# A change to a kernel

A Trainium2 kernel in raw Bass. Each change is traced through the code before it is run; then its result is given, and at the end why.

## The inputs

From the reference program:

~~~python
kernel_name = 'mk_xattn_seq_d2_seqx_r8_09d013'
~~~

The reference program's inputs, by name, type and shape:

~~~text
x: float32 [128, 64, 128]
ctx_1024: float32 [128, 64, 128]
mask_BxS2_bf1: bool [128, 64]
mask_BxSxS_ik0: int32 [128, 64, 64]
mask_BxSxS2_if1: int32 [128, 64, 64]
L0_xattn_Wq: float32 [128, 1024]
L0_xattn_Wk: float32 [128, 1024]
L0_xattn_Wv: float32 [128, 1024]
L0_xattn_Wo: float32 [1024, 128]
L0_xattn_ln_gamma: float32 [128]
L0_xattn_ln_beta: float32 [128]
L1_xattn_norm1_w: float32 [128]
L1_xattn_norm2_w: float32 [128]
L1_xattn_norm3_w: float32 [128]
L1_xattn_sa_wq: float32 [128, 128]
L1_xattn_sa_wk: float32 [128, 128]
L1_xattn_sa_wv: float32 [128, 128]
L1_xattn_sa_wo: float32 [128, 128]
L1_xattn_ca_wq: float32 [128, 128]
L1_xattn_ca_wk: float32 [128, 128]
L1_xattn_ca_wv: float32 [128, 128]
L1_xattn_ca_wo: float32 [128, 128]
L1_xattn_gate_w: float32 [8, 128]
L1_xattn_exp_w1: float32 [8, 512, 128]
L1_xattn_exp_w2: float32 [8, 128, 512]
L1_xattn_sh_w1: float32 [512, 128]
L1_xattn_sh_w2: float32 [128, 512]
~~~

## The kernel

This version passes the check below. Parts that the changes do not touch are left out, as marked.

~~~python
import numpy as np
import concourse.bass as bass
from concourse import mybir
from contextlib import ExitStack
F32 = mybir.dt.float32
BF16 = mybir.dt.bfloat16
I32 = mybir.dt.int32
U8 = mybir.dt.uint8
ALU = mybir.AluOpType
ACT = mybir.ActivationFunctionType
AX = mybir.AxisListType
P = 128
S = 64
TILES = 4
G = TILES * P
B = G // S
H = 16
D0 = 64
D1 = 8
NC0 = H * D0 // P
E = 8
NE = E + 1
# ... lines 23 to 50 stand in the diff
        count = {"LD": 2, "QK": 1, "V": 2, "QV": 3, "B0": 1, "LG": 1, "UP": HC}.get(s[0], 0)
        for part_of in range(count):
            uses[(s, part_of)] = f"proj{n % 2}"
            n += 1
        if s[0] in ("W", "XN", "ON"):
            uses[(s, 0)] = "work"
# ... lines 57 to 61 left out
BANK_OF = bank_uses()
def build(nc, x, ctx, m0, m1, m2, wq, wk, wv, wo, gamma, beta, norms, l1w, gw, w1, w2, cos, sin, ident,
          headmask, countdown, out):
    groups = x.shape[0] // G
    xg = x.rearrange("(g t p) d -> g p t d", t=TILES, p=P)
# ... lines 67 to 71 left out
    with ExitStack() as stack:
        def sb(name, shape, dt=F32):
            return stack.enter_context(nc.sbuf_tensor(name, shape, dt))
        def sem(name):
            return stack.enter_context(nc.semaphore(name))
# ... lines 77 to 80 left out
        w1_s, w2_s = sb("w1_s", [P, NE * HC, P]), sb("w2_s", [P, NE * HC, P])
        gamma_s, beta_s = sb("gamma_s", [P, P]), sb("beta_s", [P, P])
        norms_s = sb("norms_s", [P, 3])
        cos_s, sin_s = sb("cos_s", [P, S]), sb("sin_s", [P, S])
        ident_s, ident_b = sb("ident_s", [P, P]), sb("ident_b", [P, P], BF16)
        headmask_s = sb("headmask_s", [P, H // 2])
        countdown_s = sb("countdown_s", [P, E])
        halves = sb("halves", [P, 1])
        x_s, c_s = sb("x_s", [P, TILES, P]), sb("c_s", [P, TILES, P])
# ... lines 90 to 96 stand in the diff
        prob = sb("prob", [P, 2, H * S])
        probT = sb("probT", [P, NC0, P])
        attT = sb("attT", [P, NC0, P])
        rowmax, rowsum, rowinv = sb("rowmax", [P, H]), sb("rowsum", [P, H]), sb("rowinv", [P, H])
        nT = sb("nT", [P, G])
        q1 = sb("q1", [P, G])
        k1 = sb("k1", [P, B, H // 2, S])
        v1 = sb("v1", [P, TILES, 2, NC0, 2, D1 + 1])
        inv1 = sb("inv1", [P, H])
        o1, o1T = sb("o1", [P, P]), sb("o1T", [P, P])
        h = sb("h", [P, TILES, P])
        xn = sb("xn", [P, 2, P])
        square, total = sb("square", [P, P]), sb("total", [P, 1])
        var0, rstd0 = sb("var0", [P, TILES]), sb("rstd0", [P, TILES])
# ... lines 111 to 117 stand in the diff
        eq, key = sb("eq", [P, TILES, E]), sb("key", [P, TILES, E])
        first, second, lg2, gates = (sb(n, [P, TILES, E]) for n in ("first", "second", "lg2", "gates"))
        top1, top2, keymax, gap, e2, den, g1, g2 = (
            sb(n, [P, TILES]) for n in ("top1", "top2", "keymax", "gap", "e2", "den", "g1", "g2"))
        proj = stack.enter_context(nc.psum_tensor("proj", [P, 2, 512], F32))
        score = stack.enter_context(nc.psum_tensor("score", [P, 2, 512], F32))
        turn = stack.enter_context(nc.psum_tensor("turn", [P, 2, 512], F32))
        down = stack.enter_context(nc.psum_tensor("down", [P, 512], F32))
        work = stack.enter_context(nc.psum_tensor("work", [P, 512], F32))
        def pj(step, n):
            return proj[:, int(BANK_OF[(step, n)][-1]), :]
        per = {}
        def counted(name, n):
            s = sem(name)
            per[name] = (s, n)
            return name
        for name, n in (
            ("pe_xc", 2), ("pe_qk", 2 * NC0), ("pe_v", TILES), ("pe_s", 3 * TILES), ("pe_pt", 6 * TILES),
            ("pe_pv0", 2 * TILES), ("pe_pv1", 2 * TILES), ("pe_on", 2 * TILES), ("pe_w", 3 * TILES),
# ... lines 137 to 147 stand in the diff
            counted(name, n)
        s_w0, s_wv, s_w1, s_w2, s_l1 = sem("load_wqk"), sem("load_wv"), sem("load_w1"), sem("load_w2"), sem("load_l1")
        s_tab = sem("load_tables")
        s_x, s_c, s_m = sem("load_x"), sem("load_ctx"), sem("load_masks")
        s_move = [sem("partners_moved0"), sem("partners_moved1")]
        s_out = sem("stored")
        s_init, s_idb = sem("buffers_initialised"), sem("identity_bf16")
        s_chainA, s_chainB = sem("vector_chain_a"), sem("vector_chain_b")
        def after(eng, name, it, n):
            s, k = per[name]
            eng.wait_ge(s, it * k + (n + 1))
        def done(ins, name):
# ... lines 160 to 206 stand in the diff
            sp.dma_start(cos_s[:], cos).then_inc(s_tab, 16)
            sp.dma_start(sin_s[:], sin).then_inc(s_tab, 16)
            sp.dma_start(ident_s[:], ident).then_inc(s_tab, 16)
            sp.dma_start(headmask_s[:], headmask).then_inc(s_tab, 16)
            sp.dma_start(countdown_s[:], countdown).then_inc(s_tab, 16)
            sp.dma_start(gamma_s[:], gamma.partition_broadcast(P)).then_inc(s_tab, 16)
            sp.dma_start(beta_s[:], beta.partition_broadcast(P)).then_inc(s_tab, 16)
            sp.dma_start(norms_s[:], norms).then_inc(s_tab, 16)
            def iteration(ia, first):
                def released(name, n):
                    if not first:
                        after(sp, name, ia - 1, n)
                released("pe_xc", 1)
                sp.dma_start(c_s[:], cg[ia]).then_inc(s_c, 16)
                released("dve_w", TILES - 1)
                sp.dma_start(x_s[:], xg[ia]).then_inc(s_x, 16)
                for b in range(2):
                    sp.dma_start(m0_s[b * S:(b + 1) * S], m0g[ia, b].partition_broadcast(S)).then_inc(s_m, 16)
                sp.dma_start(m1_s[:], m1g[ia]).then_inc(s_m, 16)
                sp.dma_start(m2_s[:], m2g[ia]).then_inc(s_m, 16)
                if first:
                    sp.dma_start(wq_s[:], wq).then_inc(s_w0, 16)
                    sp.dma_start(wk_s[:], wk).then_inc(s_w0, 16)
                    sp.dma_start(wv_s[:], wv).then_inc(s_wv, 16)
                    sp.dma_start(wo_s[:], wo).then_inc(s_wv, 16)
                    sp.dma_start(l1w_s[:], l1w).then_inc(s_l1, 16)
                    sp.dma_start(gw_s[:], gw).then_inc(s_l1, 16)
                    sp.dma_start(w1_s[:], w1).then_inc(s_w1, 16)
                    sp.dma_start(w2_s[:], w2).then_inc(s_w2, 16)
                for pair in range(NC0):
                    after(sp, "dve_sin", ia, 2 * pair + 1)
                    r = pair % 2
                    for quad in range(4):
                        to = quad ^ 1
                        sp.dma_start(part_m[32 * to:32 * to + 32, r], part_s[32 * quad:32 * quad + 32, r])\
                          .then_inc(s_move[r], 16)
# ... lines 243 to 247 left out
        def _(pool):
            nc.gpsimd.memset(halves[:], -0.5).then_inc(s_init, 1)
            nc.gpsimd.memset(v0[:], 0.0).then_inc(s_init, 1)
            nc.gpsimd.memset(v1[:], 0.0).then_inc(s_init, 1)
            pool.wait_ge(s_init, 3)
# ... lines 253 to 264 stand in the diff
                    elif kind == "PT" and step[1] == 0:
                        t = step[2]
                        after(pool, "dve_inv", ia, t)
                        pr = prob[:, t % 2].rearrange("p (h k) -> p h k", h=H)
                        done(nc.gpsimd.tensor_tensor(pr, pr, rowinv[:].unsqueeze(2).to_broadcast([P, H, S]), ALU.mult),
                             "pool_norm")
                    elif kind == "W":
                        a, t = step[1:]
                        if a == 0:
                            after(pool, "dve_var0", ia, t)
                            done(nc.gpsimd.tensor_tensor(rstd0[:, t:t + 1], var0[:, t:t + 1], halves[:], ALU.pow), "pool_rstd0")
                        else:
                            after(pool, "dve_var1", ia, TILES * a + t)
                            done(nc.gpsimd.tensor_tensor(rstd1[:, a, t:t + 1], var1[:, a, t:t + 1], halves[:], ALU.pow),
                                 "pool_rstd1")
                    elif kind == "LN":
                        t = step[1]
                        after(pool, "dve_var1", ia, t)
                        done(nc.gpsimd.tensor_tensor(rstd1[:, 0, t:t + 1], var1[:, 0, t:t + 1], halves[:], ALU.pow),
                             "pool_rstd1")
                    elif kind == "B0":
                        pass
                    elif kind == "DN":
                        e = step[1]
                        after(pool, "dve_wt", ib, e)
                        if e == 0:
                            if not is_zero(ib):
                                pool.wait_ge(s_out, ib * 16)
# ... lines 293 to 320 stand in the diff
                        for b in range(2):
                            for cc in range(2):
# ... lines 323 to 328 stand in the diff
                        done(nc.scalar.activation(prob[:, t % 2], prob[:, t % 2], ACT.Exp,
                                                  scale=float((D1 if a else D0) ** -0.5)), "act_exp")
                    elif kind == "PT":
                        a, t = step[1:]
                        for half in range(2):
                            after(act, "pe_pt", ia, 2 * (TILES * a + t) + half)
                            done(nc.scalar.copy(probT[:, 4 * half:4 * half + 4], turn[:, half, :]), "act_pt")
                    elif kind == "PV" and step[1] == 0:
                        t = step[2]
                        for half in range(2):
# ... lines 339 to 357 stand in the diff
                            for cc in range(2):
                                ins = nc.scalar.copy(v1[cc * S:(cc + 1) * S, :, b, :, cc, 0:D1],
                                                     src[b * S:(b + 1) * S, :, :, cc])
                        done(ins, "act_v1")
# ... lines 362 to 365 left out
                    elif kind == "B0":
                        after(act, "pe_h3", ib, 0)
                        done(nc.scalar.mul(hn3T[:], pj(step, 0), norms_s[:, 2:3]), "act_h3")
                    elif kind == "LG":
                        after(act, "dve_gap", ib, 0)
                        done(nc.scalar.activation(e2[:], gap[:], ACT.Exp), "act_e2")
                    elif kind == "UP":
# ... lines 373 to 394 stand in the diff
                    links[which] += 1
                    ins.then_inc(s, 1)
                    dve.wait_ge(s, it * k + links[which])
                def mean_square(src, dst, a, t):
                    link(nc.vector.tensor_tensor_reduce(out=square[:], in0=src, in1=src, scale=1.0, scalar=0.0,
                                                        op0=ALU.mult, op1=ALU.add, accum_out=total[:]))
                    done(nc.vector.tensor_scalar(dst, total[:], 1.0 / P, 1e-5, ALU.mult, ALU.add), "dve_var1")
# ... lines 402 to 426 stand in the diff
                        a, t = step[1:]
                        after(dve, "pe_s", ia, TILES * a + t)
                        sc = score[:].rearrange("p n (h k) -> p (n h) k", k=S)
                        pr = prob[:, t % 2].rearrange("p (h k) -> p h k", h=H)
# ... lines 431 to 437 stand in the diff
                        if a == 0:
                            after(dve, "act_exp", ia, t)
                            link(nc.vector.tensor_reduce(rowsum[:], pr, AX.X, ALU.add))
# ... lines 441 to 443 left out
                    elif kind == "W":
                        a, t = step[1:]
# ... lines 446 to 452 stand in the diff
                            done(nc.vector.tensor_tensor(ht, x_s[:, t], work[:, 0:P], ALU.add), "dve_w")
                            after(dve, "dve_w", ia, t)
                            link(nc.vector.tensor_reduce(total[:], ht, AX.X, ALU.add))
                            link(nc.vector.tensor_scalar(mean0[:], total[:], 1.0 / P, None, ALU.mult))
                            link(nc.vector.tensor_scalar(ht, ht, mean0[:], None, ALU.subtract))
                            link(nc.vector.tensor_tensor_reduce(out=square[:], in0=ht, in1=ht, scale=1.0, scalar=0.0,
                                                                op0=ALU.mult, op1=ALU.add, accum_out=total[:]))
                            done(nc.vector.tensor_scalar(var0[:, t:t + 1], total[:], 1.0 / P, 1e-3, ALU.mult, ALU.add),
                                 "dve_var0")
                        else:
                            done(nc.vector.tensor_tensor(ht, ht, work[:, 0:P], ALU.add), "dve_w")
                            after(dve, "dve_w", ia, TILES * a + t)
                            mean_square(ht, var1[:, a, t:t + 1], a, t)
                    elif kind == "LN":
                        t = step[1]
                        ht = h[:, t]
# ... lines 469 to 474 left out
                    elif kind == "RN":
# ... lines 476 to 478 left out
                            after(dve, "pe_xn", ia, TILES * (a - 1) + t - 2)
                        done(nc.vector.tensor_scalar(xn[:, t % 2], h[:, t], rstd1[:, a - 1, t:t + 1], None, ALU.mult),
                             "dve_xn")
                    elif kind == "QV":
# ... lines 483 to 489 stand in the diff
                        a, t = step[1:]
                        after(dve, "pe_pv1", ia, TILES * (a - 1) + t)
                        o = turn[:, 0, 0:H * (D1 + 1)].rearrange("p (h d) -> p h d", h=H)
                        link(nc.vector.reciprocal(inv1[:], o[:, :, D1]))
# ... lines 494 to 497 left out
                    elif kind == "B0":
                        after(dve, "pool_rstd1", ib, 3 * TILES - 1)
                        for t in range(TILES):
                            ins = nc.vector.tensor_scalar(hn3[:, t], h[:, t], rstd1[:, 2, t:t + 1], None, ALU.mult)
                        done(ins, "dve_hn3")
                    elif kind == "LG":
# ... lines 504 to 507 left out
                        done(nc.vector.tensor_copy(lg[:], pj(step, 0)[:, 0:TILES * E].rearrange("p (t e) -> p t e", e=E)), "dve_lg")
                        after(dve, "dve_lg", ib, 0)
                        for src, top, pick in ((lg, top1, first_of["first"]), (lg2, top2, first_of["second"])):
                            link(nc.vector.tensor_reduce(top[:], src[:], AX.X, ALU.max), "B")
                            link(nc.vector.tensor_tensor(eq[:], src[:], wide(top), ALU.is_equal), "B")
                            link(nc.vector.tensor_tensor(key[:], eq[:], cd, ALU.mult), "B")
                            link(nc.vector.tensor_reduce(keymax[:], key[:], AX.X, ALU.max), "B")
                            link(nc.vector.tensor_tensor(pick[:], key[:], wide(keymax), ALU.is_equal), "B")
                            if src is lg:
                                link(nc.vector.tensor_scalar(lg2[:], pick[:], -BIG, None, ALU.mult), "B")
                                link(nc.vector.tensor_tensor(lg2[:], lg2[:], lg[:], ALU.add), "B")
                        done(nc.vector.tensor_tensor(gap[:], top2[:], top1[:], ALU.subtract), "dve_gap")
# ... lines 520 to 529 stand in the diff
                        if e >= 2:
# ... lines 531 to 562 stand in the diff
                            done(ins, "pe_xc")
                    elif kind == "QK":
# ... lines 565 to 578 stand in the diff
                            ins = nc.tensor.matmul(pj(step, n), cT[:, t * P:(t + 1) * P], wv_s[:, n * 512:(n + 1) * 512],
                                                   start=True, stop=True)
                        done(ins, "pe_v")
                    elif kind == "S":
# ... lines 583 to 599 stand in the diff
                        ts = t * P
                        if a == 0:
                            for c in range(NC0):
                                for hp in range(2):
                                    for b in range(2):
                                        rows = slice(hp * D0, hp * D0 + D0)
                                        tok = slice(ts + b * S, ts + b * S + S)
                                        ins = nc.tensor.matmul(score[b * S:(b + 1) * S, hp, c * S:(c + 1) * S],
                                                               qk[rows, c, tok], qk[rows, NC0 + c, tok],
                                                               start=False, stop=True, skip_group_check=True)
                        else:
                            for b in range(2):
                                for hp in range(2):
                                    rows = slice(hp * 64, hp * 64 + 64)
                                    ins = nc.tensor.matmul(score[b * S:(b + 1) * S, hp], q1[rows, ts + b * S:ts + b * S + S],
# ... lines 615 to 617 left out
                    elif kind == "PT":
# ... lines 619 to 623 left out
                        for half in range(2):
                            free(half)
                            for j in range(4):
                                jj = 4 * half + j
                                ins = nc.tensor.transpose(turn[:, half, j * P:(j + 1) * P],
                                                          prob[:, t % 2, jj * P:(jj + 1) * P], ident_s[:])
                            done(ins, "pe_pt")
                    elif kind == "PV":
# ... lines 632 to 636 left out
                        if a == 0:
                            for half in range(2):
                                free(half)
                                after(pe, "act_pt", ia, 2 * (TILES * a + t) + half)
                                for j in range(4):
                                    for b in range(2):
                                        jj = 4 * half + j
                                        ins = nc.tensor.matmul(turn[:, half, j * P + b * S:j * P + (b + 1) * S],
# ... lines 645 to 647 left out
                        else:
                            free(0)
                            after(pe, "act_pt", ia, 2 * (TILES * a + t) + 1)
                            for j in range(NC0):
                                for b in range(2):
                                    w = 2 * (D1 + 1)
                                    ins = nc.tensor.matmul(turn[b * S:(b + 1) * S, 0, j * w:(j + 1) * w],
# ... lines 655 to 657 left out
                    elif kind == "W":
                        a, t = step[1:]
                        free()
                        if a == 0:
                            after(pe, "act_ot", ia, 2 * t + 1)
                            for j in range(NC0):
                                ins = nc.tensor.matmul(work[:, 0:P], attT[:, j], wo_s[:, j], start=j == 0, stop=j == NC0 - 1)
                        else:
                            after(pe, "act_on", ia, TILES * (a - 1) + t)
                            ins = nc.tensor.matmul(work[:, 0:P], o1T[:], l1w_s[:, 4 * (a - 1) + 3], start=True, stop=True)
                        done(ins, "pe_w")
                    elif kind == "XN":
# ... lines 670 to 672 left out
                        done(nc.tensor.transpose(work[:, 0:P], xn[:, t % 2], ident_s[:]), "pe_xn")
                    elif kind == "ON":
                        a, t = step[1:]
                        free()
                        after(pe, "dve_on", ia, TILES * (a - 1) + t)
# ... lines 678 to 687 stand in the diff
                        done(nc.tensor.matmul(pj(step, 1), l1w_s[:, 4 * (a - 1) + 1], src[:], start=True, stop=True), "pe_qv")
                        free(2)
                        for t in range(TILES):
                            ins = nc.tensor.matmul(pj(step, 2)[:, t * P:(t + 1) * P], src[:, t * P:(t + 1) * P],
                                                   l1w_s[:, 4 * (a - 1) + 2], start=True, stop=True)
                        done(ins, "pe_qv")
                    elif kind == "B0":
                        free()
                        after(pe, "dve_hn3", ib, 0)
                        for t in range(TILES):
                            ins = nc.tensor.transpose(pj(step, 0)[:, t * P:(t + 1) * P], hn3[:, t], ident_s[:])
                        done(ins, "pe_h3")
                    elif kind == "LG":
                        free()
                        after(pe, "act_h3", ib, 0)
                        for t in range(TILES):
                            ins = nc.tensor.matmul(pj(step, 0)[:, t * E:(t + 1) * E], hn3T[:, t * P:(t + 1) * P], gw_s[:],
                                                   start=True, stop=True)
                        done(ins, "pe_lg")
                    elif kind == "UP":
# ... lines 708 to 710 left out
                        for c in range(HC):
                            free(c)
                            done(nc.tensor.matmul(pj(step, c), w1_s[:, HC * e + c], hn3T[:], start=True, stop=True), "pe_up")
                    elif kind == "DN":
                        e = step[1]
                        if e == 0:
                            pe.wait_ge(s_w2, 16)
                            if not is_zero(ib):
# ... lines 719 to 735 stand in the diff
    c = np.ascontiguousarray
    def rope_columns(w):
        return c(w.reshape(P, 2, NC0, D0 // 2, 2).transpose(0, 2, 1, 4, 3).reshape(P, NC0, P))
# ... lines 739 to 772 left out
~~~

## The check

Each version is built for the chip and then run in the instruction-level simulator with its race detector on. The run must end, and the outputs must be finite and agree with the reference within bounds. A version can fail by a data race, a semaphore race, a deadlock, NaN or inf, wrong values, a read of memory that it has not written, or a refusal by the build. The simulator fills memory that was never written with NaN and refuses most reads of bytes that still belong to an earlier tile.

## Change 1, to the kernel above

~~~diff
--- before.py
+++ after.py
@@ -23,28 +23,28 @@
 HC = 4
 MASKED = -float(2.0 ** 100)
 BIG = 3.0e38
+DVE_HEADS = 5
 def schedule():
     text = """
-    MB LD QK0 QK1 QK2 QK3 QK4 QK5 QK6 QK7 QK8 B0 QK9 QK10 QK11 LG QK12 QK13 QK14 QK15 V0 V1 S0.0
-    UP0 PT0.0 S0.1 DN0 PV0.0 V2 UP1 PT0.1 W0.0 S0.2 PV0.1 LN0 V3 DN1 PT0.2 W0.1 RN1.0 S0.3 PV0.2 LN1
-    UP2 PT0.3 W0.2 RN1.1 XN1.0 PV0.3 LN2 DN2 W0.3 XN1.1 RN1.2 LN3 UP3 XN1.2 RN1.3 XN1.3 DN3 QV1
-    S1.0 UP4 PT1.0 S1.1 DN4 PV1.0 PT1.1 ON1.0 S1.2 PV1.1 W1.0 PT1.2 ON1.1 S1.3 PV1.2 W1.1 RN2.0
-    UP5 PT1.3 ON1.2 PV1.3 W1.2 RN2.1 XN2.0 DN5 ON1.3 XN2.1 RN2.2 W1.3 UP6 XN2.2 RN2.3 XN2.3 DN6 QV2
-    S2.0 UP7 PT2.0 S2.1 DN7 PV2.0 PT2.1 ON2.0 S2.2 PV2.1 W2.0 PT2.2 ON2.1 S2.3 PV2.2 W2.1
-    UP8 PT2.3 ON2.2 PV2.3 W2.2 DN8 ON2.3 W2.3 ST
+    V0 S0.0 V1 B0 S0.1 LG UP0 PT0.0 DN0 PV0.0 S0.2 UP1 PT0.1 W0.0 V2 DN1 PV0.1 LN0 S0.3 PT0.2 W0.1 RN1.0
+    V3 UP2 PV0.2 LN1 XN1.0 LD PT0.3 DN2 W0.2 RN1.1 PV0.3 LN2 UP3 XN1.1 RN1.2 W0.3 DN3 XN1.2 LN3 QK0 QK1
+    RN1.3 QK2 XN1.3 QK3 QV1 UP4 S1.0 DN4 QK4 S1.1 PT1.0 UP5 PV1.0 QK5 S1.2 PT1.1 ON1.0 DN5 PV1.1 QK6 W1.0
+    S1.3 PT1.2 ON1.1 RN2.0 UP6 PV1.2 QK7 W1.1 XN2.0 PT1.3 ON1.2 RN2.1 DN6 PV1.3 W1.2 XN2.1 QK8 ON1.3 RN2.2
+    QK9 W1.3 XN2.2 QK10 RN2.3 QK11 XN2.3 QK12 QV2 UP7 S2.0 DN7 QK13 S2.1 PT2.0 UP8 PV2.0 QK14 S2.2 PT2.1
+    ON2.0 PV2.1 QK15 W2.0 S2.3 PT2.2 ON2.1 MB PV2.2 W2.1 PT2.3 ON2.2 DN8 PV2.3 W2.2 ON2.3 ST W2.3
     """
     steps = []
     for word in text.split():
-        kind = word.rstrip("0123456789.")
         kind = word[:2] if word[:2] in ("MB", "LD", "QK", "B0", "LG", "UP", "DN", "PT", "PV", "LN", "RN", "XN",
                                         "QV", "ON", "ST") else word[0]
         rest = "" if kind == "B0" else word[len(kind):]
         steps.append((kind,) + tuple(int(v) for v in rest.split(".") if v))
     return steps
 SCHEDULE = schedule()
-STAGE_B = ("B0", "LG", "UP", "DN", "ST")
-def part(with_a, with_b):
-    return [s for s in SCHEDULE if (with_b if s[0] in STAGE_B else with_a)]
+def stage(step):
+    return {"B0": "B", "LG": "B", "UP": "B", "DN": "B", "ST": "B", "MB": "C", "LD": "C", "QK": "C"}.get(step[0], "A")
+def part(stages):
+    return [s for s in SCHEDULE if stage(s) in stages]
 def bank_uses():
     uses, n = {}, 0
     for s in SCHEDULE:
@@ -90,7 +90,7 @@
         m0_s = sb("m0_s", [P, TILES, S], U8)
         m1_s, m2_s = sb("m1_s", [P, TILES, S], I32), sb("m2_s", [P, TILES, S], I32)
         bias = sb("bias", [P, 3, TILES, S], BF16)
-        xT, cT = sb("xT", [P, G]), sb("cT", [P, G])
+        xT, cT, cT1 = sb("xT", [P, G]), sb("cT", [P, G]), sb("cT1", [P, G])
         qk = sb("qk", [P, 2 * NC0, G])
         part_s, part_m = sb("part_s", [P, 2, 2, G]), sb("part_m", [P, 2, 2, G])
         v0 = sb("v0", [P, 2, 2, NC0, 2, D0])
@@ -111,7 +111,7 @@
         var1, rstd1 = sb("var1", [P, 3, TILES]), sb("rstd1", [P, 3, TILES])
         mean0 = sb("mean0", [P, 1])
         hn3, hn3T = sb("hn3", [P, TILES, P]), sb("hn3T", [P, G])
-        hid = sb("hid", [P, HC, G])
+        hid, tanh = sb("hid", [P, HC, G]), sb("tanh", [P, 2, G])
         acc = sb("acc", [P, TILES, P])
         weighted = sb("weighted", [P, 2, TILES, P])
         lg = sb("lg", [P, TILES, E])
@@ -137,11 +137,11 @@
             ("pe_xn", 2 * TILES), ("pe_qv", 6), ("pe_h3", 1), ("pe_lg", 1), ("pe_up", NE * HC), ("pe_dn", NE),
             ("act_xc", 2), ("act_v", TILES), ("act_exp", 3 * TILES), ("act_pt", 6 * TILES), ("act_ot", 2 * TILES),
             ("act_on", 2 * TILES), ("act_xn", 2 * TILES), ("act_q1", 2), ("act_v1", 2), ("act_h3", 1),
-            ("act_e2", 1), ("act_hid", NE * HC),
+            ("act_e2", 1), ("act_tanh", NE * HC), ("act_cT1", 1), ("act_k1", 2),
             ("dve_bias", 3), ("dve_cos", 2 * NC0), ("dve_sin", 2 * NC0), ("dve_sub", 3 * TILES),
             ("dve_inv", TILES), ("dve_k1", 2), ("dve_on", 2 * TILES), ("dve_w", 3 * TILES),
             ("dve_var0", TILES), ("dve_var1", 3 * TILES), ("dve_ln", TILES), ("dve_xn", 2 * TILES), ("dve_hn3", 1),
-            ("dve_lg", 1), ("dve_gap", 1), ("dve_gates", 1), ("dve_wt", NE),
+            ("dve_lg", 1), ("dve_hid", NE * HC), ("dve_gap", 1), ("dve_gates", 1), ("dve_wt", NE),
             ("pool_qk", 2 * NC0), ("pool_norm", TILES), ("pool_rstd0", TILES), ("pool_rstd1", 3 * TILES),
             ("pool_acc", NE),
         ):
@@ -160,47 +160,48 @@
             ins.then_inc(per[name][0], 1)
         def is_zero(it):
             return isinstance(it, int) and it == 0
-        def reader(step, n):
+        def readers(step, n):
             kind = step[0]
             if kind == "LD":
-                return "act_xc", n
+                return [("act_xc", n)]
             if kind == "QK":
-                return "dve_sin", step[1]
+                return [("dve_sin", step[1])]
             if kind == "V":
-                return "act_v", step[1]
+                return [("act_v", step[1])]
             if kind == "QV":
-                return (("act_q1", step[1] - 1), ("dve_k1", step[1] - 1), ("act_v1", step[1] - 1))[n]
+                g = step[1] - 1
+                return ([("act_q1", g)], [("dve_k1", g), ("act_k1", g)], [("act_v1", g)])[n]
             if kind == "B0":
-                return "act_h3", 0
+                return [("act_h3", 0)]
             if kind == "LG":
-                return "dve_lg", 0
+                return [("dve_lg", 0)]
             if kind == "UP":
-                return "act_hid", HC * step[1] + n
+                return [("dve_hid", HC * step[1] + n)]
             if kind == "W":
-                return "dve_w", TILES * step[1] + step[2]
+                return [("dve_w", TILES * step[1] + step[2])]
             if kind == "XN":
-                return "act_xn", TILES * (step[1] - 1) + step[2]
+                return [("act_xn", TILES * (step[1] - 1) + step[2])]
             if kind == "ON":
-                return "act_on", TILES * (step[1] - 1) + step[2]
+                return [("act_on", TILES * (step[1] - 1) + step[2])]
             if kind == "PT":
-                return "act_pt", 2 * (TILES * step[1] + step[2]) + n
+                return [("act_pt", 2 * (TILES * step[1] + step[2]) + n)]
             if kind == "PV":
-                return ("act_ot", 2 * step[2] + n) if step[1] == 0 else ("dve_on", TILES * (step[1] - 1) + step[2])
-        def bank_free(pe, steps, step, n, ia, ib):
+                return [("act_ot", 2 * step[2] + n) if step[1] == 0 else ("dve_on", TILES * (step[1] - 1) + step[2])]
+        def bank_free(pe, steps, step, n, of):
             bank = BANK_OF[(step, n)]
             uses = [(s, m) for s in steps for m in range(HC) if BANK_OF.get((s, m)) == bank]
             at = uses.index((step, n))
             if at:
                 s, m = uses[at - 1]
-                name, k = reader(s, m)
-                after(pe, name, ib if s[0] in STAGE_B else ia, k)
+                for name, k in readers(s, m):
+                    after(pe, name, of[stage(s)], k)
                 return
-            all_uses = [(s, m) for s in SCHEDULE for m in range(HC) if BANK_OF.get((s, m)) == bank]
-            for in_b, it in ((False, ia), (True, ib)):
-                mine = [(s, m) for s, m in all_uses if (s[0] in STAGE_B) == in_b]
-                if mine and it is not None and not is_zero(it):
-                    sm, count = per[reader(*mine[-1])[0]]
-                    pe.wait_ge(sm, it * count)
+            for st in "ABC":
+                mine = [(s, m) for s in SCHEDULE for m in range(HC) if BANK_OF.get((s, m)) == bank and stage(s) == st]
+                if mine and not is_zero(of[st]):
+                    for name, _ in readers(*mine[-1]):
+                        sm, count = per[name]
+                        pe.wait_ge(sm, of[st] * count)
         block = stack.enter_context(nc.Block())
         @block.sync
         def _(sp):
@@ -253,12 +254,12 @@
             for cc in range(2):
                 nc.gpsimd.memset(v1[cc * S:(cc + 1) * S, :, :, :, cc, D1:D1 + 1], 1.0).then_inc(s_init, 1)
             pool.wait_ge(s_init, 5)
-            def iteration(ia, ib, steps, first):
+            def iteration(ia, ib, ic, steps):
                 for step in steps:
                     kind = step[0]
                     if kind == "QK" and step[1] % 2:
                         pair = step[1] // 2
-                        pool.wait_ge(s_move[pair % 2], 64 * (pair // 2 + 1) + ia * (64 * NC0 // 2))
+                        pool.wait_ge(s_move[pair % 2], 64 * (pair // 2 + 1) + ic * (64 * NC0 // 2))
                         for c in range(2):
                             n = 2 * pair + c
                             done(nc.gpsimd.tensor_tensor(qk[:, n], qk[:, n], part_m[:, pair % 2, c], ALU.add), "pool_qk")
@@ -293,28 +294,32 @@
                         else:
                             after(pool, "pool_acc", ib, e - 1)
                         done(nc.gpsimd.tensor_tensor(acc[:], acc[:] if e else h[:], weighted[:, e % 2], ALU.add), "pool_acc")
-            iteration(0, None, part(True, False), True)
-            iteration(1, 0, part(True, True), False)
-            with pool.Fori(2, groups) as i:
-                iteration(i, i - 1, part(True, True), False)
-            iteration(None, groups - 1, part(False, True), False)
+            iteration(0, 0, 0, part("C"))
+            iteration(0, 0, 1, part("AC"))
+            iteration(1, 0, 2, part("ABC"))
+            with pool.Fori(2, groups - 1) as i:
+                iteration(i, i - 1, i + 1, part("ABC"))
+            iteration(groups - 1, groups - 2, groups, part("AB"))
+            iteration(groups, groups - 1, groups, part("B"))
         @block.scalar
         def _(act):
-            def iteration(ia, ib, steps, first):
+            def iteration(ia, ib, ic, steps):
                 for step in steps:
                     kind = step[0]
                     if kind == "LD":
+                        if not is_zero(ic):
+                            after(act, "pe_v", ic - 1, TILES - 1)
                         for n, dst in enumerate((xT, cT)):
-                            after(act, "pe_xc", ia, n)
+                            after(act, "pe_xc", ic, n)
                             done(nc.scalar.copy(dst[:], pj(step, n)), "act_xc")
                     elif kind == "V":
                         t = step[1]
                         after(act, "pe_v", ia, t)
-                        if first and t == 0:
+                        if is_zero(ia) and t == 0:
                             act.wait_ge(s_init, 5)
                         if t >= 2:
                             after(act, "pe_pv0", ia, 2 * (t - 2) + 1)
-                        elif not first:
+                        elif not is_zero(ia):
                             after(act, "pe_pv0", ia - 1, 2 * (t + 2) + 1)
                         n0, n1 = (int(BANK_OF[(step, n)][-1]) for n in range(2))
                         assert (n0, n1) == (0, 1)
@@ -323,6 +328,11 @@
                                 src = proj[b * S:(b + 1) * S].rearrange("p n (j c d) -> p (n j) c d", c=2, d=D0)[:, :, cc]
                                 ins = nc.scalar.copy(v0[cc * S:(cc + 1) * S, t % 2, b, :, cc], src)
                         done(ins, "act_v")
+                        if t == 0:
+                            if not is_zero(ia):
+                                after(act, "pe_qv", ia - 1, 5)
+                            after(act, "act_xc", ia, 1)
+                            done(nc.scalar.copy(cT1[:], cT[:]), "act_cT1")
                     elif kind == "S":
                         a, t = step[1:]
                         after(act, "dve_sub", ia, TILES * a + t)
@@ -339,19 +349,23 @@
                             after(act, "pe_pv0", ia, 2 * t + half)
                             if t:
                                 after(act, "pe_w", ia, t - 1)
-                            elif not first:
+                            elif not is_zero(ia):
                                 after(act, "pe_w", ia - 1, TILES - 1)
                             done(nc.scalar.copy(attT[:, 4 * half:4 * half + 4], turn[:, half, :]), "act_ot")
                     elif kind == "XN":
                         a, t = step[1:]
                         after(act, "pe_xn", ia, TILES * (a - 1) + t)
-                        if first and a == 1 and t == 0:
+                        if is_zero(ia) and a == 1 and t == 0:
                             act.wait_ge(s_tab, 8 * 16)
                         done(nc.scalar.mul(nT[:, t * P:(t + 1) * P], work[:, 0:P], norms_s[:, a - 1:a]), "act_xn")
                     elif kind == "QV":
                         a = step[1]
                         after(act, "pe_qv", ia, 3 * (a - 1))
                         done(nc.scalar.copy(q1[:], pj(step, 0)), "act_q1")
+                        after(act, "pe_qv", ia, 3 * (a - 1) + 1)
+                        for hh in range(DVE_HEADS, H // 2):
+                            ins = nc.scalar.mul(k1[:, :, hh], pj(step, 1).rearrange("p (b s) -> p b s", b=B), headmask_s[:, hh:hh + 1])
+                        done(ins, "act_k1")
                         after(act, "pe_qv", ia, 3 * (a - 1) + 2)
                         src = pj(step, 2).rearrange("p (t j c d) -> p t j c d", t=TILES, c=2, d=D1)
                         for b in range(2):
@@ -373,22 +387,28 @@
                         e = step[1]
                         for c in range(HC):
                             after(act, "pe_up", ib, HC * e + c)
-                            done(nc.scalar.activation(hid[:, c], pj(step, c), ACT.Silu), "act_hid")
+                            if HC * e + c >= 2:
+                                after(act, "dve_hid", ib, HC * e + c - 2)
+                            elif not is_zero(ib):
+                                after(act, "dve_hid", ib - 1, HC * NE + c - 2)
+                            done(nc.scalar.activation(tanh[:, c % 2], pj(step, c), ACT.Tanh, scale=0.5), "act_tanh")
                     elif kind == "ST":
                         after(act, "pool_acc", ib, NE - 1)
                         act.dma_start(og[ib], acc[:]).then_inc(s_out, 16)
-            iteration(0, None, part(True, False), True)
-            iteration(1, 0, part(True, True), False)
-            with act.Fori(2, groups) as i:
-                iteration(i, i - 1, part(True, True), False)
-            iteration(None, groups - 1, part(False, True), False)
+            iteration(0, 0, 0, part("C"))
+            iteration(0, 0, 1, part("AC"))
+            iteration(1, 0, 2, part("ABC"))
+            with act.Fori(2, groups - 1) as i:
+                iteration(i, i - 1, i + 1, part("ABC"))
+            iteration(groups - 1, groups - 2, groups, part("AB"))
+            iteration(groups, groups - 1, groups, part("B"))
             act.wait_ge(s_out, groups * 16)
-        LINKS_A, LINKS_B = 56, 17
+        LINKS_A, LINKS_B = 56, 18
         @block.vector
         def _(dve):
             dve.wait_ge(s_tab, 8 * 16)
             nc.vector.tensor_copy(ident_b[:], ident_s[:]).then_inc(s_idb, 1)
-            def iteration(ia, ib, steps, first):
+            def iteration(ia, ib, ic, steps):
                 links = {"A": 0, "B": 0}
                 def link(ins, which="A"):
                     s, it, k = (s_chainA, ia, LINKS_A) if which == "A" else (s_chainB, ib, LINKS_B)
@@ -402,25 +422,25 @@
                 for step in steps:
                     kind = step[0]
                     if kind == "MB":
-                        dve.wait_ge(s_m, 64 * (ia + 1))
-                        if not first:
-                            after(dve, "pe_s", ia - 1, 3 * TILES - 1)
+                        dve.wait_ge(s_m, 64 * (ic + 1))
+                        if not is_zero(ic):
+                            after(dve, "pe_s", ic - 1, 3 * TILES - 1)
                         for n, m in enumerate((m0_s, m1_s, m2_s)):
                             done(nc.vector.tensor_scalar(bias[:, n], m[:], 0.0, MASKED, ALU.is_equal, ALU.mult), "dve_bias")
                     elif kind == "QK":
                         n = step[1]
-                        after(dve, "pe_qk", ia, n)
+                        after(dve, "pe_qk", ic, n)
                         pair = n // 2
-                        if not first:
-                            after(dve, "pe_s", ia - 1, TILES - 1)
+                        if not is_zero(ic):
+                            after(dve, "pe_s", ic - 1, TILES - 1)
                         src = pj(step, 0).rearrange("p (b s) -> p b s", b=B)
                         tab = [tb[:].unsqueeze(1).to_broadcast([P, B, S]) for tb in (cos_s, sin_s)]
                         done(nc.vector.tensor_tensor(qk[:, n].rearrange("p (b s) -> p b s", b=B), src, tab[0], ALU.mult),
                              "dve_cos")
                         if pair >= 2:
-                            after(dve, "pool_qk", ia, 2 * (pair - 2) + 1)
-                        elif not first:
-                            after(dve, "pool_qk", ia - 1, 2 * (pair + NC0 - 2) + 1)
+                            after(dve, "pool_qk", ic, 2 * (pair - 2) + 1)
+                        elif not is_zero(ic):
+                            after(dve, "pool_qk", ic - 1, 2 * (pair + NC0 - 2) + 1)
                         done(nc.vector.tensor_tensor(part_s[:, pair % 2, n % 2].rearrange("p (b s) -> p b s", b=B),
                                                      src, tab[1], ALU.mult), "dve_sin")
                     elif kind == "S":
@@ -431,7 +451,7 @@
                         link(nc.vector.tensor_reduce(rowmax[:], sc, AX.X, ALU.max))
                         if a or t >= 2:
                             after(dve, "pe_pt", ia, 2 * (TILES * a + t - 2) + 1)
-                        elif not first:
+                        elif not is_zero(ia):
                             after(dve, "pe_pt", ia - 1, 2 * (3 * TILES + t - 2) + 1)
                         done(nc.vector.tensor_tensor(pr, sc, rowmax[:].unsqueeze(2).to_broadcast([P, H, S]), ALU.subtract),
                              "dve_sub")
@@ -446,7 +466,7 @@
                         after(dve, "pe_w", ia, TILES * a + t)
                         ht = h[:, t]
                         if a == 0:
-                            if first:
+                            if is_zero(ia):
                                 dve.wait_ge(s_x, 16)
                             elif t == 0:
                                 after(dve, "pool_acc", ib, 0)
@@ -483,7 +503,7 @@
                         a = step[1]
                         after(dve, "pe_qv", ia, 3 * (a - 1) + 1)
                         kp = pj(step, 1).rearrange("p (b s) -> p b s", b=B)
-                        for hh in range(H // 2):
+                        for hh in range(DVE_HEADS):
                             ins = nc.vector.tensor_scalar(k1[:, :, hh], kp, headmask_s[:, hh:hh + 1], None, ALU.mult)
                         done(ins, "dve_k1")
                     elif kind == "PV" and step[1]:
@@ -520,10 +540,21 @@
                         after(dve, "act_e2", ib, 0)
                         link(nc.vector.tensor_scalar_add(den[:], e2[:], 1.0), "B")
                         link(nc.vector.reciprocal(g1[:], den[:]), "B")
+                        link(nc.vector.tensor_scalar(g1[:], g1[:], 0.5, None, ALU.mult), "B")
                         link(nc.vector.tensor_tensor(g2[:], e2[:], g1[:], ALU.mult), "B")
                         link(nc.vector.tensor_tensor(gates[:], first_of["first"][:], wide(g1), ALU.mult), "B")
                         link(nc.vector.tensor_tensor(key[:], first_of["second"][:], wide(g2), ALU.mult), "B")
                         done(nc.vector.tensor_tensor(gates[:], gates[:], key[:], ALU.add), "dve_gates")
+                    elif kind == "UP":
+                        e = step[1]
+                        if e:
+                            after(dve, "pe_dn", ib, e - 1)
+                        elif not is_zero(ib):
+                            after(dve, "pe_dn", ib - 1, NE - 1)
+                        for c in range(HC):
+                            after(dve, "act_tanh", ib, HC * e + c)
+                            done(nc.vector.scalar_tensor_tensor(out=hid[:, c], in0=tanh[:, c % 2], scalar=1.0, in1=pj(step, c),
+                                                                op0=ALU.add, op1=ALU.mult), "dve_hid")
                     elif kind == "DN":
                         e = step[1]
                         after(dve, "pe_dn", ib, e)
@@ -531,32 +562,33 @@
                             after(dve, "pool_acc", ib, e - 2)
                         src = down[:].rearrange("p (t d) -> p t d", t=TILES)
                         if e == 0:
-                            done(nc.vector.tensor_copy(weighted[:, 0], src), "dve_wt")
+                            done(nc.vector.tensor_scalar(weighted[:, 0], src, 0.5, None, ALU.mult), "dve_wt")
                         else:
                             if e == 1:
                                 after(dve, "dve_gates", ib, 0)
                             done(nc.vector.tensor_tensor(weighted[:, e % 2], src,
                                                          gates[:, :, e - 1:e].to_broadcast([P, TILES, P]), ALU.mult), "dve_wt")
-                assert ia is None or links["A"] == LINKS_A, links
-                assert ib is None or links["B"] == LINKS_B, links
+                assert links["A"] in (0, LINKS_A) and links["B"] in (0, LINKS_B), links
             first_of = {"first": first, "second": second}
-            iteration(0, None, part(True, False), True)
-            iteration(1, 0, part(True, True), False)
-            with dve.Fori(2, groups) as i:
-                iteration(i, i - 1, part(True, True), False)
-            iteration(None, groups - 1, part(False, True), False)
+            iteration(0, 0, 0, part("C"))
+            iteration(0, 0, 1, part("AC"))
+            iteration(1, 0, 2, part("ABC"))
+            with dve.Fori(2, groups - 1) as i:
+                iteration(i, i - 1, i + 1, part("ABC"))
+            iteration(groups - 1, groups - 2, groups, part("AB"))
+            iteration(groups, groups - 1, groups, part("B"))
         @block.tensor
         def _(pe):
-            def iteration(ia, ib, steps, first):
+            def iteration(ia, ib, ic, steps):
                 for step in steps:
                     kind = step[0]
                     def free(n=0):
-                        bank_free(pe, steps, step, n, ia, ib)
+                        bank_free(pe, steps, step, n, {"A": ia, "B": ib, "C": ic})
                     if kind == "LD":
                         for n, (src, s) in enumerate(((x_s, s_x), (c_s, s_c))):
-                            if first:
+                            if is_zero(ic):
                                 pe.wait_ge(s_tab, 8 * 16)
-                            pe.wait_ge(s, 16 * (ia + 1))
+                            pe.wait_ge(s, 16 * (ic + 1))
                             free(n)
                             for t in range(TILES):
                                 ins = nc.tensor.transpose(pj(step, n)[:, t * P:(t + 1) * P], src[:, t], ident_s[:])
@@ -565,14 +597,14 @@
                         n = step[1]
                         free()
                         if n == 0:
-                            after(pe, "act_xc", ia, 1)
-                            if first:
+                            after(pe, "act_xc", ic, 1)
+                            if is_zero(ic):
                                 pe.wait_ge(s_w0, 32)
                         w, src = (wq_s, xT) if n < NC0 else (wk_s, cT)
                         done(nc.tensor.matmul(pj(step, 0), w[:, n % NC0], src[:], start=True, stop=True), "pe_qk")
                     elif kind == "V":
                         t = step[1]
-                        if first and t == 0:
+                        if is_zero(ia) and t == 0:
                             pe.wait_ge(s_wv, 32)
                         for n in range(2):
                             free(n)
@@ -583,17 +615,18 @@
                         a, t = step[1:]
                         if a or t:
                             after(pe, "dve_sub", ia, TILES * a + t - 1)
-                        elif not first:
+                        elif not is_zero(ia):
                             after(pe, "dve_sub", ia - 1, 3 * TILES - 1)
                         if t == 0:
                             if a == 0:
                                 after(pe, "dve_bias", ia, 2)
                                 after(pe, "pool_qk", ia, 2 * NC0 - 1)
-                                if first:
+                                if is_zero(ia):
                                     pe.wait_ge(s_idb, 1)
                             else:
                                 after(pe, "act_q1", ia, a - 1)
                                 after(pe, "dve_k1", ia, a - 1)
+                                after(pe, "act_k1", ia, a - 1)
                         for hp in range(2):
                             nc.tensor.matmul(score[:, hp].rearrange("p (h k) -> p h k", k=S), ident_b[:],
                                              bias[:, a, t].unsqueeze(1).to_broadcast([P, H // 2, S]), start=True, stop=True)
@@ -678,10 +711,12 @@
                         done(nc.tensor.transpose(work[:, 0:P], o1[:], ident_s[:]), "pe_on")
                     elif kind == "QV":
                         a = step[1]
-                        if first and a == 1:
+                        if is_zero(ia) and a == 1:
                             pe.wait_ge(s_l1, 32)
                         after(pe, "act_xn", ia, TILES * a - 1)
-                        src = nT if a == 1 else cT
+                        src = nT if a == 1 else cT1
+                        if a == 2:
+                            after(pe, "act_cT1", ia, 0)
                         free(0)
                         done(nc.tensor.matmul(pj(step, 0), l1w_s[:, 4 * (a - 1)], nT[:], start=True, stop=True), "pe_qv")
                         free(1)
@@ -719,17 +754,19 @@
                                 after(pe, "dve_wt", ib - 1, NE - 1)
                         else:
                             after(pe, "dve_wt", ib, e - 1)
-                        after(pe, "act_hid", ib, HC * e + HC - 1)
+                        after(pe, "dve_hid", ib, HC * e + HC - 1)
                         for t in range(TILES):
                             for c in range(HC):
                                 ins = nc.tensor.matmul(down[:, t * P:(t + 1) * P], hid[:, c, t * P:(t + 1) * P],
                                                        w2_s[:, HC * e + c], start=c == 0, stop=c == HC - 1)
                         done(ins, "pe_dn")
-            iteration(0, None, part(True, False), True)
-            iteration(1, 0, part(True, True), False)
-            with pe.Fori(2, groups) as i:
-                iteration(i, i - 1, part(True, True), False)
-            iteration(None, groups - 1, part(False, True), False)
+            iteration(0, 0, 0, part("C"))
+            iteration(0, 0, 1, part("AC"))
+            iteration(1, 0, 2, part("ABC"))
+            with pe.Fori(2, groups - 1) as i:
+                iteration(i, i - 1, i + 1, part("ABC"))
+            iteration(groups - 1, groups - 2, groups, part("AB"))
+            iteration(groups, groups - 1, groups, part("B"))
 def layout(inputs):
     a = {k: np.ascontiguousarray(v) for k, v in inputs.items()}
     tokens = a["x"].shape[0] * S
~~~

### Trace

1. The diff in order.
- Schedule: new order, with `MB LD QK` now stage C and everything else A or B. `part(stages)` selects steps.
- Buffers: `cT1` (2 KiB per partition) and `tanh` (4 KiB per partition) added.
- Counters: `act_hid` replaced by `act_tanh`, `act_cT1`, `act_k1`, `dve_hid`.
- `readers` returns lists; `bank_free` walks stages A, B, C.
- Pool, scalar, vector and tensor bodies take `ia, ib, ic`; `LINKS_B` becomes 18; there are six calls per engine.
- Scalar: `LD` waits on `pe_v`, `cT1` is copied at V0, part of `k1` is written, Tanh replaces Silu.
- Vector: 5 heads of `k1`, `hid` from `tanh` and PSUM, gates halved, `weighted[:, 0]` halved.
- Tensor: waits renamed; QV2 reads `cT1`.
- No hunk touches the printed body of the sync engine's `iteration(ia, first)`.

2. Sequence. The first calls are (0,0,0,"C"), (0,0,1,"AC"), (1,0,2,"ABC"). The first one runs LD, QK0..QK15, MB for group 0. The second runs stage A of group 0 with stage C of group 1 woven in. In the steady loop ia=i, ic=i+1, so group i+1 is loaded and transposed while group i is in stage A.

3. Call 1. PE at LD waits `s_x >= 16`, `s_c >= 16` and the tables. The sync engine with `first` skips the releases, so both arrive. ACT writes `xT`, `cT`. QK0 waits `act_xc >= 2` and `s_w0 >= 32`. DVE makes `dve_cos` and `dve_sin` 1..16, and Pool adds partners after `s_move[r] >= 64*(pair//2+1)`. Bank reuse within the call goes through `readers`: QK1 after QK0 follows the bank's earlier use. The call finishes with `dve_bias = 3` and `pool_qk = 16`.

4. Call 2, the start. At V0 the free test has at == 0. `of["A"]` and `of["B"]` are 0 and skip; `of["C"]` is 1, so PE waits `dve_sin >= 16`. That is met and covers the last C reader of either proj bank. V0 reads `cT`, covered by QK0's earlier wait on `act_xc`. S0.0 waits `dve_bias >= 3`, `pool_qk >= 16` and `s_idb >= 1`, all reachable.

5. Does overwriting `cT` at LD of group 1 race with V of group 0 or the `cT1` copy? ACT waits `after(act, "pe_v", ic - 1, TILES - 1)`, which is `pe_v >= 4`. V3 stands before LD, and PE matmuls complete in order, so the earlier QK reads of `xT` are also done. The `cT1` copy at V0 is earlier on ACT than the `act_pt` copies that PE waits for at PV0.0, before V3, so ACT's `pe_v` wait covers it too. That access is ordered.

6. Where does group 1's `x_s` come from? There is one buffer, `x_s [P, TILES, P]`. On the sync queue, in iteration 1:
`released("pe_xc", 1)` gives `pe_xc >= 2`, met by call 1, so `c_s` is loaded.
`released("dve_w", TILES - 1)` gives `after(sp, "dve_w", 0, 3)`, hence `dve_w >= 12*0 + 4 = 4`. Only then does `sp.dma_start(x_s[:], xg[ia]).then_inc(s_x, 16)` issue. Before this point the sync loop has to pass the `dve_sin` waits of group 0, which are met.

7. Who brings `dve_w` to 4? The only `done(..., "dve_w")` lines are in the vector W steps, one per step. The fourth is W0.3, whose tensor_tensor reads `x_s[:, 3]`, and it first waits `after(dve, "pe_w", ia, TILES * a + t)`, i.e. `pe_w >= 4`. PE raises `pe_w` to 4 only at its own W0.3.

8. Position of LD in the new text: `... PT0.1 W0.0 V2 DN1 PV0.1 LN0 S0.3 PT0.2 W0.1 RN1.0 V3 UP2 PV0.2 LN1 XN1.0 LD PT0.3 DN2 W0.2 RN1.1 PV0.3 LN2 UP3 XN1.1 RN1.2 W0.3`. With "AC", PE has executed W0.0 and W0.1 when it reaches LD. It then meets `pe.wait_ge(s, 16 * (ic + 1))` with s = `s_x` and ic = 1: `s_x >= 32`. The value is 16.
The cycle is: PE LD waits for `s_x = 32`; the x load waits for `dve_w = 4`; DVE W0.3 waits for `pe_w = 4`; PE W0.3 stands behind LD in PE's program. The Trainium skill's architecture page gives each engine its own instruction stream with semaphores as the only meeting, and its TensorE page lets only LDWEIGHTS be pulled ahead, while matmuls stay in order. A semaphore wait on PE is therefore not passed by W0.3.

9. Could the count be met otherwise? `s_x` is incremented only by the x load, 16 per sync iteration, so iteration 1 must issue it. The sync wait could be weaker only if the release index pointed at group 0's W0.1 or lower; it names `TILES - 1`. In the previous order LD of the next group followed the whole of the previous group's stage A, so the same release was harmless. Lines 243 to 247 are left out; they can only close the sync function and drive its calls, and the printed body fixes this load's wait for ia = 1 whether the call is unrolled or in a loop. Passing `first` as true there would remove the hold, but that would also reload the weights, and the argument is unchanged by the diff.

10. Is anything earlier in call 2 faulty? ACT V0 waits `s_init >= 5`. S0.1 waits `dve_sub >= 1`. PT0.0 to PT0.2 and PV0.0 to PV0.2 free the turn banks through `act_pt` and `act_ot`; some of those lines are left out and unchanged. W0.0 on DVE waits `s_x >= 16`. RN1.0 and XN1.0 need `pool_rstd1`, whose Pool steps at LN0 wait on `dve_var1 >= 1`, made by DVE. All of these precede LD and none depends on group 1. No unordered access shows up before the stop.

11. Remaining places, briefly.
- Tanh: silu(x) = 0.5·x·(1+tanh(x/2)). `hid` holds twice that, and the 0.5 returns through `g1` (hence `g2`, derived from it) and through `weighted[:, 0]`. Link B gains one, 17 to 18.
- `tanh` slots: ACT waits `dve_hid` two back, and DVE waits `act_tanh` before reading. The PSUM input is a single one, `pj(step, c)`, which the Trainium skill's PSUM page allows for VectorE.
- `k1`: heads 0..4 on DVE and 5..7 on ACT, both awaited at S. These two may read one proj bank at once, since ACT and DVE both wait only on `pe_qv`. The skill's PSUM page counts reads against reads in one bank and quadrant as a collision. QV1 of group 0 lies behind LD, so it is never reached.

12. Forecast: the first stop is certain on every schedule. PE halts at group 1's LD with `s_x` at 16, and sync, DVE and PE wait on each other for ever. The ACT/DVE double read of the QV bank is the second suspicion, met later and only if execution got that far. A deadlock is expected.

Verdict before the run: it deadlocks (chance of passing: 3 in 100).

### Result

The version deadlocked.

~~~text
DeadlockException: Deadlock detected!
simulate(): machine quiescent with 21 timeline(s) still parked — deadlock:
  core 0 I-117: parked on SemWait { wait: SyncWait { sync_type: semaphore, id: 136, ant_name: Some("dve_w"), wait_mode: sem_ge_imm, wait_value: Some(4), wait_reg: None }, receive_overhead_ns: 0 }
  core 0 I-2282: parked on SemWait { wait: SyncWait { sync_type: semaphore, id: 108, ant_name: Some("pe_w"), wait_mode: sem_ge_imm, wait_value: Some(3), wait_reg: None }, receive_overhead_ns: 11 }
  core 0 I-307: parked on SemWait { wait: SyncWait { sync_type: semaphore, id: 137, ant_name: Some("dve_var0"), wait_mode: sem_ge_imm, wait_value: Some(3), wait_reg: None }, receive_overhead_ns: 35 }
[cut]
~~~

## Trying a fix

Step 8 found it. I-117, at `dve_w` 4, is the x load; `pe_w` 3 and `dve_var0` 3 are `W0.2` on DVE and Pool, also behind `LD`, one step before the trace's `W0.3`. PE's own line is cut. `LD` must follow `W0.3`, which frees single-buffered `x_s`.

~~~diff
--- before.py
+++ after.py
@@ -28,5 +28,5 @@
     text = """
     V0 S0.0 V1 B0 S0.1 LG UP0 PT0.0 DN0 PV0.0 S0.2 UP1 PT0.1 W0.0 V2 DN1 PV0.1 LN0 S0.3 PT0.2 W0.1 RN1.0
-    V3 UP2 PV0.2 LN1 XN1.0 LD PT0.3 DN2 W0.2 RN1.1 PV0.3 LN2 UP3 XN1.1 RN1.2 W0.3 DN3 XN1.2 LN3 QK0 QK1
+    V3 UP2 PV0.2 LN1 XN1.0 PT0.3 DN2 W0.2 RN1.1 PV0.3 LN2 UP3 XN1.1 RN1.2 W0.3 DN3 XN1.2 LN3 LD QK0 QK1
     RN1.3 QK2 XN1.3 QK3 QV1 UP4 S1.0 DN4 QK4 S1.1 PT1.0 UP5 PV1.0 QK5 S1.2 PT1.1 ON1.0 DN5 PV1.1 QK6 W1.0
     S1.3 PT1.2 ON1.1 RN2.0 UP6 PV1.2 QK7 W1.1 XN2.0 PT1.3 ON1.2 RN2.1 DN6 PV1.3 W1.2 XN2.1 QK8 ON1.3 RN2.2
~~~

PE now issues `W0.3` before it waits at `LD`, so `dve_w` reaches 4 and the x load goes out. `LD` stays behind `V3` and before `QK0`. It crosses only `UP3` on the proj banks, four uses, so every bank parity and the assert on `V` hold; no buffer or count is added. A fault in a later, unexecuted step remains possible, such as the shared ACT and DVE reads at `QV`. Chance of passing: 85 in 100.

The patched version failed with a data race.

~~~text
PsumBankConflict: PSUM bank conflict (core 0): Activation READ(proj) and the earlier DVE READ(proj) both use PSUM bank 1, partitions 0-31, and nothing orders them: the earlier instruction is DVE instruction #117 and engine Activation is only synchronized with DVE instructions through #112. Two engines may not access one 2048-byte PSUM bank within the same 32-partition quadrant at the same time, reads included and whether or not their bytes overlap (here partitions 0-127 on DVE and 0-127 on Activation): the bank is one single-ported RAM per partition and the hardware does not arbitrate. On trn2 the NEFF runs to completion and NRT reports TRAINIUM_NC_ERROR_TYPE_PSUM_COLLISION (NRT_EXEC_COMPLETED_WITH_ERR, code 1004), a colliding read can return corrupted data and a colliding Activation or DVE write is mostly dropped; measured for every pairing of a PE write, an Activation read or write and a DVE read or write in one block, clean across quadrants and across banks. Order the two with a semaphore wait, or put them on different banks. (neuron-cc's scheduler fences such pairs, in a pass con
~~~

### A second try, on top of the first

The first fault is gone: moving `LD` cured the deadlock, and the run now meets a second fault that the deadlock hid, the one suspected in step 11. DVE's `QV` branch reads `pj(step, 1)` in `DVE_HEADS` = 5 instructions, while the change's new ACT loop reads the same tile for heads 5 to 7. Counting three words from `QV1` back through the schedule puts that tile in bank 1. Both sides wait only for `pe_qv` at `3 * (a - 1) + 1`, which fits ACT knowing DVE through #112 and meeting #117, five later. The text is cut after its advice. A repair can order the two reads: ACT can wait for `dve_k1`, since DVE's `QV` waits for nothing ACT does afterwards. In `UP` the second read already waits for `act_tanh`.

~~~diff
--- before.py
+++ after.py
@@ -364,4 +364,5 @@
                         done(nc.scalar.copy(q1[:], pj(step, 0)), "act_q1")
                         after(act, "pe_qv", ia, 3 * (a - 1) + 1)
+                        after(act, "dve_k1", ia, a - 1)
                         for hh in range(DVE_HEADS, H // 2):
                             ins = nc.scalar.mul(k1[:, :, hh], pj(step, 1).rearrange("p (b s) -> p b s", b=B), headmask_s[:, hh:hh + 1])
~~~

`dve_k1` rises once per `QV`, so index `a - 1` covers all five DVE reads before ACT's three. DVE reaches `done(ins, "dve_k1")` without needing `act_k1` or `act_v1`, so no cycle closes, and `readers` still holds the next matmul for both. `QV2` is mended by the same line. Other PSUM readers are handed over through PE or `act_tanh`. The remaining risk is a fault in stage overlaps not yet run. Chance of passing: 85 in 100.

The patched version passed the check.

The run confirms that both patches together pass the check; the patched version was not run on a chip. Ordering the `QV` reads is a cure, and `QV2` shares it. It gives up the overlap of the two engines' reads, and the earlier move gives up `LD`'s place before `W0.3`; the x load itself waited for `W0.3` in either order. "Counting three words from `QV1` back" does not give the bank, though the bank named is right: the count starts at `V0`, 32 proj uses precede `QV1`, and so its second tile has bank 1.

## Why change 1 failed

The first rule comes from the code: a wait may not precede, on its own engine, work that must run before the wait can be met, directly or through other engines. In the earlier kernel the same release was harmless, because PE reached the next `LD` after all of the previous group's `W0` steps. The second comes from PSUM: two engines' reads of one bank and quadrant need an order. DVE alone read that `QV` tile before.

A chip would hang too: the debugging page names unsatisfiable semaphore waits as a cause of hangs (not run).

The trace in hindsight. The forecast was right, and for the real cause. Steps 6 to 8 decided it. DVE stopped already at `W0.2`, one tile before the `W0.3` through which the trace drew its cycle.

Step 9 rested in part on the left-out end of the sync function; the result settles that doubt.

Step 11's second fault was hidden behind the deadlock. The run after the first try met it as a bank conflict, and the patched version, with the two reads ordered, passes.

To carry over. When a software pipeline moves a load's consumer ahead of part of the previous group's work, compare each release wait before that load with the consumer's new place: neither the step that meets the release nor any work that it waits for may stand behind the consumer on the consumer's engine. When two engines access one PSUM bank in the same quadrant, order the accesses, reads against reads included.
